# A change to a kernel

A Trainium2 kernel in raw Bass for eight cores. Each change is traced through the code before it is run; then its result is given, and at the end why.

## The inputs

From the reference program:

~~~python
kernel_name = 'mk_prb_d1_jaxref_1024_f0a4fb'
~~~

The reference program's inputs, by name, type and shape, before any split over the cores:

~~~text
L0_attn_x: float32 [2, 8192, 1024]
L0_attn_norm1_scale: float32 [1024]
L0_attn_norm2_scale: float32 [1024]
L0_attn_w_qkv: float32 [1024, 3072]
L0_attn_w_out: float32 [1024, 1024]
L0_attn_w_gate: float32 [1024, 1024]
L0_attn_b_gate: float32 [1024]
L0_attn_pos_bias: float32 [44, 16]
L0_attn_w_ffn_gate: float32 [1024, 2816]
L0_attn_w_ffn_up: float32 [1024, 2816]
L0_attn_w_ffn_down: float32 [2816, 1024]
L0_attn_offsets: int32 [44]
L0_ffn_w1_w: float32 [4096, 1024]
L0_ffn_w1_s: float32 [4096]
L0_ffn_w2_w: float32 [4096, 1024]
L0_ffn_w2_s: float32 [4096]
L0_ffn_h1_w: float32 [4096, 4096]
L0_ffn_h1_s: float32 [4096]
L0_ffn_h2_w: float32 [4096, 4096]
L0_ffn_h2_s: float32 [4096]
L0_ffn_w3_w: float32 [1024, 4096]
L0_ffn_w3_s: float32 [1024]
~~~

## The kernel

This version passes the check below. Parts that the changes do not touch are left out, as marked.

~~~python
from contextlib import ExitStack
import numpy as np
import ml_dtypes
import concourse.bass as bass
import concourse.mybir as mybir
from concourse.bass_utils import run_bass_kernel_spmd
F32 = mybir.dt.float32
BF16 = mybir.dt.bfloat16
AF = mybir.ActivationFunctionType
ALU = mybir.AluOpType
AX = mybir.AxisListType
BF = ml_dtypes.bfloat16
D = 1024
H = 16
NCORES = 8
OWN = 2048
FFA = 2816
FFH = 4096
QT_N = OWN // 128
NEG = -1.0e30
FORMS = ("B11", "B21", "B22", "T1", "T2", "T3", "T4")
ORDER = ("B11", "T1", "T2", "T3", "B21", "T4", "B22")
T_AT = {"T1": 1, "T3": 2, "T2": 3, "T4": 4}
QUARTER = {"A11": 0, "A12": 1, "A21": 2, "A22": 3}
DENSE = 128
GL = 384
C_G1, C_G2, C_S1, C_S2, C_H1, C_H2, C_S3, C_CV, C_TOK, C_TB, C_N = 0, 8, 16, 48, 80, 112, 144, 152, 156, 172, 173
def _runs(positions):
    runs = []
    i, n = 0, len(positions)
    while i < n:
        j = i + 1
        step = positions[j] - positions[i] if j < n else 1
        while j < n and positions[j] - positions[j - 1] == step:
            j += 1
        runs.append((i, step, j - i))
        i = j
    return runs
def _split(offsets):
    desc = sorted((int(o) for o in offsets), reverse=True)
    sparse = [o for o in desc if o > DENSE]
    return desc, sparse, [o for o in desc if o <= DENSE]
def build_nc(offsets):
    desc, sparse, dense = _split(offsets)
    NSP = len(sparse)
    assert NSP >= 1 and dense
    HALO = ((max(desc) + 511) // 512) * 512
    TOT = OWN + HALO
    NB = TOT // 512
    HB = HALO // 512
    nc = bass.Bass("TRN2", target_bir_lowering=False)
    def din(name, shape, dt=F32):
        return nc.dram_tensor(name, shape, dt, kind="ExternalInput")
    def dint(name, shape, dt):
        return nc.dram_tensor(name, shape, dt, kind="Internal")
# ... lines 56 to 69 left out
    out_t = nc.dram_tensor("out", [8, 128, OWN], F32, kind="ExternalOutput")
# ... lines 71 to 82 left out
    def sem(name):
        return ctx.enter_context(nc.semaphore(name))
    def sb(stack, name, shape, dt):
        return stack.enter_context(nc.sbuf_tensor(name, shape, dt))
    def ps(stack, name, shape, dt=F32):
        return stack.enter_context(nc.psum_tensor(name, shape, dt))
# ... lines 89 to 99 left out
    def cst(c, n=1):
        return s_cst[:, c:c + n]
# ... lines 102 to 201 left out
    R = [s_R0, s_R1]
# ... lines 203 to 217 left out
    p_S = ps(sp2, "p_S", [128, 1024])
    p_av = ps(sp2, "p_av", [128, 512])
    p_T = ps(sp2, "p_T", [128, 1024], BF16)
    sp2.close()
    p_o = [ps(sp1, f"p_o{i}", [128, 512]) for i in range(2)]
    p_sr = [ps(sp1, f"p_sr{i}", [128, 512]) for i in range(2)]
    sp1.close()
    pA, pB = p_f[0][:, 0:512], p_f[0][:, 512:1024]
    pXY = [p_f[1][:, 0:512], p_f[1][:, 512:1024]]
    q_cst, q_x, q_wm = sem("q_cst"), [sem(f"q_x{i}") for i in range(2)], [sem(f"q_wm{i}") for i in range(8)]
    q_bg, q_bsp = sem("q_bg"), sem("q_bsp")
    q_scat, q_gtab, q_grep = sem("q_scat"), sem("q_gtab"), sem("q_grep")
    q_xn = sem("q_xn")
    q_st = [sem(f"q_st{i}") for i in range(2)]
    q_b = [sem(f"q_b{i}") for i in range(9)]
    q_hs = [sem(f"q_hs{i}") for i in range(3)]
    q_xh = sem("q_xh")
    q_spA, q_spB = sem("q_spA"), sem("q_spB")
    q_F = {f: sem(f"q_F{f}") for f in FORMS}
    q_R0 = [sem(f"q_R0{i}") for i in range(4)]
    q_R1 = sem("q_R1")
    q_ksp = [sem(f"q_ksp{i}") for i in range(2)]
    q_qu = [sem(f"q_qu{i}") for i in range(2)]
    q_kv = [sem(f"q_kv{i}") for i in range(4)]
    q_gu = [sem(f"q_gu{i}") for i in range(2)]
    q_tab, q_gd, q_id = sem("q_tab"), sem("q_gd"), sem("q_id")
    q_xx = [sem(f"q_xx{i}") for i in range(2)]
    q_o1 = [sem(f"q_o1{i}") for i in range(2)]
    q_wo, q_gT, q_xnb, q_r1 = sem("q_wo"), [sem(f"q_gT{i}") for i in range(2)], sem("q_xnb"), sem("q_r1")
    q_fl = [sem(f"q_fl{i}") for i in range(2)]
    q_out = [sem(f"q_out{i}") for i in range(2)]
    t_stat, t_gm, t_f, t_h, t_p = sem("t_stat"), sem("t_gm"), sem("t_f"), sem("t_h"), sem("t_p")
    t_qk, t_av, t_o, t_sr = sem("t_qk"), sem("t_av"), sem("t_o"), sem("t_sr")
    t_tr, t_gt, t_pt = sem("t_tr"), sem("t_gt"), sem("t_pt")
    v_init, v_xb, v_var, v_apl, v_ga = sem("v_init"), sem("v_xb"), sem("v_var"), sem("v_apl"), sem("v_ga")
    v_f, v_e, v_s, v_t, v_p = sem("v_f"), sem("v_e"), sem("v_s"), sem("v_t"), sem("v_p")
    v_att, v_fix, v_fin = sem("v_att"), sem("v_fix"), sem("v_fin")
    v_r1, v_xn2, v_pre = sem("v_r1"), sem("v_xn2"), sem("v_pre")
    a_sq, a_m2, a_ln, a_ev, a_sig = sem("a_sq"), sem("a_m2"), sem("a_ln"), sem("a_ev"), sem("a_sig")
    a_f, a_h, a_p, a_psp, a_ex = sem("a_f"), sem("a_h"), sem("a_p"), sem("a_psp"), sem("a_ex")
    a_qk, a_gt, a_pt = sem("a_qk"), sem("a_gt"), sem("a_pt")
    a_rq, a_rr = sem("a_rq"), sem("a_rr")
    def own(b):
        return b >= HB
    apl_end = []
    n = 0
    for b in range(NB):
        n += 12 if own(b) else 10
        apl_end.append(n)
    gm_evac, gm_first = [], []
    na = nv = 0
    for b in range(NB):
        gm_first.append(len(gm_evac))
        for tt in range(4):
            for w in range(4 if own(b) else 2):
                for half in range(2):
                    if w < 3:
                        na += 1
                        gm_evac.append((a_ev, na))
                    else:
                        nv += 1
                        gm_evac.append((v_ga, nv))
    N_GM, N_EV, N_GA = len(gm_evac), na, nv
    def ev_before(b, tt):
        return 16 * min(b, HB) + 24 * max(0, b - HB) + (6 if own(b) else 4) * tt
    def ga_before(b, tt):
        return 8 * max(0, b - HB) + (2 * tt if own(b) else 0)
    NP = 64
    STEPS = []
    for r in range(2):
        STEPS += [("W", r, j) for j in range(16)] + [("H", r, i) for i in range(32)]
    first_point, n_points = [], 0
    for (kind, _, _) in STEPS:
        first_point.append(n_points)
        n_points += 4 if kind == "W" else 5
    NU = QT_N * 4
    base = [u * n_points // NU for u in range(NU)] + [n_points]
    att_v, att_t, att_a, att_s = {}, {}, {}, {}
    def put(table, point, what, u):
        table.setdefault(point, []).append((what, u))
    for u in range(NU):
        if u:
            put(att_v, base[u], "close", u - 1)
            put(att_t, base[u], "values", u - 1)
            put(att_t, base[u] + 3, "gT", u - 1)
            put(att_a, base[u] + 3, "gcopy", u - 1)
            put(att_s, base[u] + 4, "store", u - 1)
        put(att_v, base[u], "prod", u)
        put(att_t, base[u], "qkT", u)
        put(att_a, base[u], "qkcopy", u)
        put(att_t, base[u] + 1, "scores", u)
        put(att_v, base[u] + 1, "sums", u)
        if u + 1 < NU:
            put(att_s, base[u] + 2, "kvload", u + 1)
        put(att_v, base[u] + 2, "soft", u)
        put(att_a, base[u] + 2, "exps", u)
        put(att_v, base[u] + 4, "weigh", u)
        put(att_t, base[u] + 4, "PT", u)
        put(att_a, base[u] + 4, "ptcopy", u)
        put(att_v, base[u] + 5, "total", u)
        if u + 2 < NU:
            put(att_s, base[u] + 6, "load", u + 2)
        if u % 16 == 15 and u + 1 < NU:
            put(att_s, base[u] + 4, "table", u // 16 + 1)
    def n_qk(u):
        return 2 * u + (u + 15) // 16
    NV = 16
    sp_runs = _runs(sparse)
    def tg(r, oc, w):
        return 64 * r + 2 * oc + w + 1
    OFF = (0, 2)
    occ = [[] for _ in range(9)]
    landed = [0] * 9
    b_w12, free_w12, land_w12 = {}, {}, {}
    b_h, free_h, land_h = {}, {}, {}
    xh_blk, xh_free = [], []
    for r in range(2):
        x_blk = [(OFF[r] + 6 + n) % 9 for n in range(3)]
        xh_blk.append(x_blk)
        xh_free.append([occ[b] for b in x_blk])
        for b in x_blk:
            occ[b] = [(t_f, tg(r, 31, 1))]
        for oc in range(32):
            b = OFF[r] + oc % 6
            b_w12[r, oc], free_w12[r, oc] = b, occ[b]
            landed[b] += 16
            land_w12[r, oc] = (q_b[b], landed[b])
            occ[b] = [(t_f, tg(r, oc, 1))]
        for i in range(32):
            g = 32 * r + i
            gone = [("A11", [(t_h, 7 * g + 1), (v_s, 4 * g + 3)]), ("S1", [(t_h, 7 * g + 2), (v_s, 4 * g + 2)]),
                    ("S2", [(t_h, 7 * g + 3), (v_s, 4 * g + 4)]), ("A21", [(t_h, 7 * g + 4)]),
                    ("A22", [(t_h, 7 * g + 6)]), ("A12", [(t_h, 7 * g + 5), (v_s, 4 * g + 4)]),
                    ("S4", [(t_h, 7 * g + 7)])]
            for k, (what, free) in enumerate(gone):
                b = (OFF[r] + 7 * i + k) % 9
                b_h[g, what], free_h[g, what] = b, occ[b]
                if what[0] == "A":
                    landed[b] += 16
                    land_h[g, what] = (q_b[b], landed[b])
                occ[b] = free
    def a_out(g, what):
        last = g % 32 == 15
        return 5 * g + {"P1": 1, "C11": 2, "C22": 4 if last else 3, "C21": 3 if last else 4, "C12": 5}[what]
    def n_t(g):
        return 4 * (32 * (g // 32) + 16 + g % 32)
    spA, spB = {}, {}
    nA = nB = 0
    for g in range(NP):
        if g % 32 != 15:
            nA += 16
        spA[g] = nA
        if g % 32 < 15:
            nB += 16
        spB[g] = nB
    sched = []
    n_slab = 0
    for hf in range(2):
        for oc in range(8):
            sched.append(("w3", hf, oc, n_slab + oc))
        n_slab += 8
    for th in range(2):
        for oc in range(22):
            sched.append(("fg", th, oc, n_slab + oc // 2))
            sched.append(("fu", th, oc, n_slab + oc // 2))
        n_slab += 11
    for oc in range(8):
        for th in range(2):
            sched.append(("fd", th, oc, n_slab + oc))
    n_slab += 8
    evac = []
    na = nv = 0
    for (kind, _, _, _) in sched:
        if kind == "fg":
# ... lines 392 to 400 left out
    def done(kind, f, oc):
        return evac[G_of[(kind, f, oc)]][1]
    def tensor_prog(t):
# ... lines 404 to 451 left out
        def gT(u):
            t.wait_ge(v_fin, 2 * (u + 1))
            t.wait_ge(a_pt, u + 1)
            for c in range(2):
                mm = t.transpose(p_T[:, 768 + c * 128:768 + (c + 1) * 128], s_gd[:, c * 128:(c + 1) * 128], s_id[:, :])
            mm.then_inc(t_gt, 1)
        def scores(u):
            n = u + u // 16 + 1
            t.wait_ge(a_qk, n_qk(u + 1))
            if u:
                t.wait_ge(v_att, NV * (u - 1) + 5)
            for h in range(4):
                r0, ch = (h % 2) * 64, h // 2
                for j in range(2):
                    c0 = (h % 2) * 512 + ch * 256 + j * 128
                    mm = t.matmul(p_S[:, c0:c0 + 128], qT3[r0:r0 + 64, ch, :], kT3[(n - 1 + j) & 1][r0:r0 + 64, ch, :],
                                  start=True, stop=True, tile_position=(r0, 0))
            mm.then_inc(t_qk, 1)
        def PT(u):
            t.wait_ge(a_ex, 4 * (u + 1))
            t.wait_ge(a_qk, n_qk(u + 1))
            if u:
                t.wait_ge(a_gt, u)
            for c in range(8):
                mm = t.transpose(p_T[:, c * 128:(c + 1) * 128], s_P[:, c * 128:(c + 1) * 128], s_id[:, :])
            mm.then_inc(t_pt, 1)
        def values(u):
            n = u + u // 16 + 1
            t.wait_ge(a_pt, u + 1)
            if u:
                t.wait_ge(v_fin, 2 * (u - 1) + 1)
            for h in range(4):
                for j in range(2):
                    mm = t.matmul(p_av[:, h * 64:(h + 1) * 64], PT3[:, 2 * h + j, :],
                                  s_kvt[(n - 1 + j) & 3][:, 256 + h * 64:256 + (h + 1) * 64],
                                  start=(h == 0 and j == 0), stop=(h == 3 and j == 1))
            mm.then_inc(t_av, 1)
        def attend(point):
            for (what, u) in att_t.get(point, ()):
                if what == "qkT":
                    qkT(u)
                elif what == "scores":
                    scores(u)
                elif what == "PT":
                    PT(u)
                elif what == "values":
                    values(u)
                else:
                    gT(u)
        def up(r, oc, w):
            if w == 0:
                t.wait_ge(*land_w12[r, oc])
                if oc:
                    t.wait_ge(a_f, 32 * r + oc)
                elif r:
                    t.wait_ge(a_h, a_out(31, "C11"))
                    t.wait_ge(v_e, 5 * 31 + 4)
            elif oc:
                t.wait_ge(v_f, 2 * (32 * r + oc))
            elif r:
                t.wait_ge(v_e, 5 * 31 + 5)
            wt = blk[b_w12[r, oc]]
            for kc in range(8):
                xh = blk[xh_blk[r][kc // 2]] if kc < 6 else s_stB[:, :]
                for b in range(2):
                    c0 = (kc & 1) * 1024 + b * 512
                    mm = t.matmul(p_f[w][:, b * 512:(b + 1) * 512], wt[:, w * 1024 + kc * 128:w * 1024 + (kc + 1) * 128],
                                  xh[:, c0:c0 + 512], start=(kc == 0), stop=(kc == 7))
            mm.then_inc(t_f, 1)
# ... lines 521 to 535 left out
                        t.wait_ge(a_h, a_out(g - 1, "C" + form[1:]))
                    else:
                        t.wait_ge(v_t, n_t(g - 1) + T_AT[form])
                mm = t.matmul(bank, wt[:, j * 128:(j + 1) * 128], s_F[form][:, j * 512:(j + 1) * 512],
                              start=(start and j == 0), stop=(j == 15), skip_group_check=not start)
            mm.then_inc(t_h, 1)
        def pair(g, s):
            r, i = g // 32, g % 32
            X, Y = pXY[g & 1], pXY[1 - (g & 1)]
            p0 = first_point[s]
            attend(p0)
            t.wait_ge(*land_h[g, "A11"])
            if i:
                t.wait_ge(a_h, a_out(g - 1, "C11"))
            else:
                t.wait_ge(a_f, 32 * (r + 1))
            product(g, pA, "A11", "B11")
            attend(p0 + 1)
            t.wait_ge(v_s, 4 * g + 1)
            if i:
                t.wait_ge(v_e, 5 * (g - 1) + 2)
            else:
                t.wait_ge(v_f, 64 * (r + 1))
            product(g, X, "S1", "T1")
            t.wait_ge(v_s, 4 * g + 2)
            if i:
                t.wait_ge(v_e, 5 * (g - 1) + 4)
            product(g, pB, "S2", "T2")
            attend(p0 + 2)
            t.wait_ge(v_s, 4 * g + 3)
            if i:
                t.wait_ge(v_e, 5 * (g - 1) + 5)
            product(g, Y, "A21", "T3")
            attend(p0 + 3)
            t.wait_ge(*land_h[g, "A12"])
            t.wait_ge(a_h, a_out(g, "P1"))
            product(g, pA, "A12", "B21", start=False)
            t.wait_ge(*land_h[g, "A22"])
            t.wait_ge(v_e, 5 * g + 1)
            product(g, pB, "A22", "T4")
            attend(p0 + 4)
            t.wait_ge(v_s, 4 * g + 4)
            t.wait_ge(v_e, 5 * g + 3)
            product(g, X, "S4", "B22", start=False)
        def out_proj(b):
            t.wait_ge(q_gT[b & 1], 16 * (b // 2 + 1))
            if b == 0:
                t.wait_ge(q_wo, 16)
                t.wait_ge(v_fin, 2 * NU)
                t.wait_ge(a_gt, NU)
            for oc in range(8):
                oi = b * 8 + oc
                if oi >= 2:
                    t.wait_ge(v_r1, oi - 1)
                for kc in range(8):
                    mm = t.matmul(p_o[oi & 1][:, :], wo3[:, kc, oc * 128:(oc + 1) * 128], gT3[b & 1][:, kc, :],
                                  start=(kc == 0), stop=(kc == 7))
                mm.then_inc(t_o, 1)
        def norm2(b):
            t.wait_ge(a_rq, b + 1)
            if b >= 2:
                t.wait_ge(a_rr, 2 * (b - 2) + 1)
            for c in range(8):
                mm = t.matmul(p_sr[b & 1][:, :], s_ones[:, :], rq3[:, c, :], start=(c == 0), stop=(c == 7))
            mm.then_inc(t_sr, 1)
        t.wait_ge(*gm_evac[N_GM - 3])
        t.wait_ge(a_ev, N_EV)
        t.wait_ge(v_ga, N_GA)
        t.wait_ge(q_id, 16)
        for s, (kind, r, i) in enumerate(STEPS):
            if kind == "W":
                if i == 0:
                    t.wait_ge(q_xh, 64 * (r + 1))
                for n in range(4):
                    attend(first_point[s] + n)
                    up(r, 2 * i + n // 2, n & 1)
            else:
                pair(32 * r + i, s)
        values(NU - 1)
        gT(NU - 1)
        for G, (kind, f, oc, sl) in enumerate(sched):
            t.wait_ge(q_hs[(sl + 1) % 3], 16 * (sl // 3 + 1))
            if G == 0:
                t.wait_ge(a_h, a_out(NP - 1, "C11"))
                t.wait_ge(v_e, 5 * (NP - 1) + 4)
            elif G == 1:
                t.wait_ge(v_e, 5 * (NP - 1) + 5)
            else:
                t.wait_ge(*evac[G - 2])
            w = slab[(sl + 1) % 3]
            n_kc, w0 = {"w3": (32, 0), "fg": (8, (oc & 1) * 2048), "fu": (8, (oc & 1) * 2048 + 1024), "fd": (22, 0)}[kind]
            if kind == "fg" and oc == 0:
                t.wait_ge(v_xn2, 16 * (f + 1))
            if kind == "w3" and f == 1 and oc == 0:
                t.wait_ge(q_R1, 16)
            for kc in range(n_kc):
                if kind == "w3" and f == 0 and oc == 0 and kc % 8 == 0:
                    t.wait_ge(q_R0[kc // 8], 16)
                if oc == 0 and kind == "fd" and kc in (0, 21):
                    t.wait_ge(v_p, done("fu", f, 20 if kc == 0 else 21))
                for b in range(2):
                    if kind == "w3":
                        at = (kc // 2) * 2048 + ((1, 0), (2, 3))[kc & 1][b] * 512
                        src = R[f][:, at:at + 512]
                    elif kind == "fd":
                        src = hatt[:, kc, f * 1024 + b * 512:f * 1024 + (b + 1) * 512]
                    else:
                        src = xn23[:, kc, f * 1024 + b * 512:f * 1024 + (b + 1) * 512]
                    mm = t.matmul(p_f[G & 1][:, b * 512:(b + 1) * 512], w[:, w0 + kc * 128:w0 + (kc + 1) * 128], src,
                                  start=(kc == 0), stop=(kc == n_kc - 1))
            mm.then_inc(t_p, 1)
            if kind == "w3" and f == 1:
                (norm2 if oc & 1 else out_proj)(oc // 2)
    def vector_prog(v):
        v.memset(s_gpb[:, :], NEG).then_inc(v_init, 1)
        def cast(b):
            p = b & 1
            v.wait_ge(q_x[p], 16 * (b // 2 + 1))
            if b:
                v.wait_ge(t_stat, b)
            v.tensor_copy(s_xb[:, :], s_x32[p][:, :]).then_inc(v_xb, 1)
        def variance(b):
            v.wait_ge(t_stat, b + 1)
            v.wait_ge(a_m2, b + 1)
            if b:
                v.wait_ge(a_ln, 4 * b)
            v.tensor_sub(s_var[:, :], p_s2[b & 1][:, :], s_m2[:, :]).then_inc(v_var, 1)
            v.wait_ge(v_var, 2 * b + 1)
            v.tensor_scalar_max(s_var[:, :], s_var[:, :], 0.0).then_inc(v_var, 1)
        def center(b):
            p = b & 1
            for hh in range(2):
                cs = slice(4 * hh, 4 * hh + 4)
                v.tensor_sub(x323[p][:, cs, :], x323[p][:, cs, :],
                             p_s1[p][:, :].unsqueeze(1).broadcast_to((128, 4, 512))).then_inc(v_apl, 1)
        def scaled(b):
            p = b & 1
            n0 = apl_end[b - 1] if b else 0
            v.wait_ge(a_ln, 4 * (b + 1))
            if own(b):
                if b > HB:
                    v.wait_ge(q_xn, 16 * (b - HB))
                for hh in range(2):
                    cs = slice(4 * hh, 4 * hh + 4)
                    v.wait_ge(v_apl, n0 + hh + 1)
                    v.tensor_mul(xn3[:, cs, :], x323[p][:, cs, :],
                                 s_rstd[p][:, :].unsqueeze(1).broadcast_to((128, 4, 512))).then_inc(v_apl, 1)
            if b >= 2:
                v.wait_ge(t_gm, gm_first[b - 1])
# ... lines 685 to 690 left out
        def gates(b, tt):
            n0 = ga_before(b, tt)
            for half in range(2):
                v.wait_ge(t_gm, gm_first[b] + 8 * tt + 6 + half + 1)
                if n0 + half >= 2:
                    v.wait_ge(a_sig, n0 + half - 1)
                v.tensor_tensor(s_gt[half][:, :], p_gm[(gm_first[b] + 8 * tt + 6 + half) & 3][:, :],
                                s_bg[:, half * 512:(half + 1) * 512], ALU.add).then_inc(v_ga, 1)
# ... lines 699 to 718 left out
        def prod(u):
            i = u & 1
            if u == 0:
                v.wait_ge(q_bsp, 16)
                v.wait_ge(v_init, 3 + NSP)
            v.wait_ge(q_ksp[i], 16 * len(sp_runs) * (u // 2 + 1))
            v.wait_ge(q_qu[i], 16 * (u // 2 + 1))
            v.tensor_mul(prod3, ksp3[i][:, :, 0:256],
                         s_qu[i][:, :].unsqueeze(1).broadcast_to((128, NSP, 256))).then_inc(v_att, 1)
        def sums(u):
            qt, h4 = u % 16, u // 16
            n0 = NV * u
            v.wait_ge(v_att, n0 + 1)
            v.tensor_reduce(s_ssp[:, :], s_prod[:, :].rearrange("p (n d) -> p n d", d=64),
                            axis=AX.X, op=ALU.add).then_inc(v_att, 1)
            v.wait_ge(v_att, n0 + 2)
            v.tensor_add(ssp3, ssp3, bsp3[:, :, 4 * h4:4 * h4 + 4]).then_inc(v_att, 1)
            v.wait_ge(v_att, n0 + 3)
            v.tensor_add(ssp3, ssp3, mask3[:, qt, :].unsqueeze(2).broadcast_to((128, NSP, 4))).then_inc(v_att, 1)
# ... lines 738 to 759 left out
        def weigh(u):
            i = u & 1
            v.wait_ge(a_psp, u + 1)
            v.tensor_mul(prod4, ksp3[i][:, :, 256:512].rearrange("p o (h d) -> p o h d", h=4),
                         psp3.unsqueeze(3).broadcast_to((128, NSP, 4, 64))).then_inc(v_att, 1)
            v.tensor_reduce(s_ds[:, :], s_psp[:, :].rearrange("p (o h) -> p h o", o=NSP),
                            axis=AX.X, op=ALU.add).then_inc(v_att, 1)
        def total(u):
            n0 = NV * u
            v.wait_ge(v_att, n0 + 11)
# ... lines 770 to 781 left out
        def close(u):
            v.wait_ge(t_av, u + 1)
            v.wait_ge(v_att, NV * (u + 1))
            v.tensor_add(s_acc[:, :], p_av[:, 0:256], s_acc[:, :]).then_inc(v_fin, 1)
            if u:
                v.wait_ge(q_gd, 16 * u)
            v.wait_ge(v_fin, 2 * u + 1)
            v.tensor_mul(s_gd[:, :], s_acc[:, :], s_gr[:, :]).then_inc(v_fin, 1)
        def attend(point):
            for (what, u) in att_v.get(point, ()):
                if what == "prod":
                    prod(u)
                elif what == "sums":
                    sums(u)
                elif what == "soft":
                    soft(u)
                elif what == "weigh":
                    weigh(u)
                elif what == "total":
                    total(u)
                else:
                    close(u)
        def forms(n0, g11, g12, g21, g22, out):
            v.tensor_sub(out["T1"], g12, g11).then_inc(v_t, 1)
            v.tensor_sub(out["T3"], g22, g12).then_inc(v_t, 1)
            v.wait_ge(v_t, n0 + 1)
            v.tensor_sub(out["T2"], g22, out["T1"]).then_inc(v_t, 1)
            v.wait_ge(v_t, n0 + 3)
            v.tensor_sub(out["T4"], g21, out["T2"]).then_inc(v_t, 1)
        def in_place(i):
            return {f: s_F[f][:, i * 512:(i + 1) * 512] for f in FORMS}
        def gated(r, oc):
            v.wait_ge(t_f, tg(r, oc, 1))
            v.wait_ge(a_f, 32 * r + oc + 1)
            if r and oc == 0:
                v.wait_ge(q_spA, spA[31])
            F = in_place(oc // 2)
            for b in range(2):
                dst = F["B2" + "12"[b]] if oc & 1 else (tA["G12"] if b else F["B11"])
                v.scalar_tensor_tensor(dst, p_f[1][:, b * 512:(b + 1) * 512], cst(C_S2 + oc),
                                       si[oc & 1][:, b * 512:(b + 1) * 512], ALU.mult, ALU.mult).then_inc(v_f, 1)
        def forms_up(r, j):
            v.wait_ge(v_f, 2 * (32 * r + 2 * j + 1) + 2)
            F = in_place(j)
            forms(4 * (32 * r + j), F["B11"], tA["G12"], F["B21"], F["B22"], F)
        def forms_h(g):
            i = g % 32
            v.wait_ge(a_h, a_out(g, "C12"))
            if i < 15:
                if i:
                    v.wait_ge(q_spB, spB[g - 1])
                elif g:
                    v.wait_ge(q_spB, spB[g - 1])
                forms(n_t(g), tA["B11"], tA["G12"], tA["B21"], tA["B22"], tB)
            else:
                F = in_place(15)
                forms(n_t(g), F["B11"], tA["G12"], F["B21"], F["B22"], F)
        def release(waits):
            for (q, val) in waits:
                v.wait_ge(q, val)
        def sums_early(g):
            v.wait_ge(*land_h[g, "A21"])
            v.wait_ge(*land_h[g, "A22"])
            release(free_h[g, "S1"])
            v.tensor_add(blk[b_h[g, "S1"]], blk[b_h[g, "A21"]], blk[b_h[g, "A22"]]).then_inc(v_s, 1)
            v.wait_ge(*land_h[g, "A11"])
            release(free_h[g, "S2"])
            v.wait_ge(v_s, 4 * g + 1)
            v.tensor_sub(blk[b_h[g, "S2"]], blk[b_h[g, "S1"]], blk[b_h[g, "A11"]]).then_inc(v_s, 1)
            v.tensor_sub(blk[b_h[g, "A21"]], blk[b_h[g, "A11"]], blk[b_h[g, "A21"]]).then_inc(v_s, 1)
        def sum_late(g):
            v.wait_ge(*land_h[g, "A12"])
            release(free_h[g, "S4"])
            v.wait_ge(v_s, 4 * g + 2)
            v.tensor_sub(blk[b_h[g, "S4"]], blk[b_h[g, "A12"]], blk[b_h[g, "S2"]]).then_inc(v_s, 1)
        def last_out(g):
            v.wait_ge(t_h, 7 * g + 7)
            v.wait_ge(v_e, 5 * g + 3)
            v.tensor_add(t1, pXY[g & 1], t1).then_inc(v_e, 1)
        def pair(g, s):
            r, i = g // 32, g % 32
            X, Y = pXY[g & 1], pXY[1 - (g & 1)]
            p0 = first_point[s]
            if i:
                last_out(g - 1)
            attend(p0)
            if 0 < i <= 16:
                forms_h(g - 1)
            sum_late(g)
            attend(p0 + 1)
            v.wait_ge(t_h, 7 * g + 3)
            v.wait_ge(a_h, a_out(g, "P1"))
            v.tensor_add(t1, pB, t1).then_inc(v_e, 1)
            attend(p0 + 2)
            v.wait_ge(t_h, 7 * g + 4)
            v.wait_ge(v_e, 5 * g + 1)
            if i:
                v.wait_ge(a_h, a_out(g - 1, "C21"))
            v.tensor_add(t2, Y, t1).then_inc(v_e, 1)
            v.wait_ge(v_e, 5 * g + 2)
            if i:
                v.wait_ge(a_h, a_out(g - 1, "C22"))
            v.tensor_add(t3, X, t2).then_inc(v_e, 1)
            attend(p0 + 3)
            if i < 31:
                sums_early(g + 1)
            v.wait_ge(t_h, 7 * g + 6)
            v.tensor_add(t2, pB, t2).then_inc(v_e, 1)
            attend(p0 + 4)
            if i == 31:
                last_out(g)
        def residual(b):
            v.wait_ge(q_xnb, 16 * (b + 1))
            if b:
                v.wait_ge(q_r1, 16 * b)
                v.wait_ge(a_rq, b)
                v.wait_ge(v_xn2, 8 * b)
            for oc in range(8):
                oi = b * 8 + oc
                v.wait_ge(t_o, oi + 1)
                v.tensor_add(r13[:, oc, :], p_o[oi & 1][:, :], xnb3[:, oc, :]).then_inc(v_r1, 1)
        def norm2(b):
            v.wait_ge(a_rr, 2 * (b + 1))
            v.wait_ge(v_r1, 8 * (b + 1))
            for c in range(8):
                v.scalar_tensor_tensor(xn23[:, c, b * 512:(b + 1) * 512], r13[:, c, :], cst(C_G2 + c),
                                       s_rr[b & 1][:, :], ALU.mult, ALU.mult).then_inc(v_xn2, 1)
        def preadd(k):
            i = k & 1
            v.wait_ge(q_fl[i], 32 * (k // 2 + 1))
            v.tensor_add(s_rl[i][:, :], s_rl[i][:, :], s_ol[i][:, :]).then_inc(v_pre, 1)
        for s, (kind, r, i) in enumerate(STEPS):
            if kind == "W":
                for n in range(4):
                    attend(first_point[s] + n)
                    if n & 1:
                        gated(r, 2 * i + n // 2)
                forms_up(r, i)
                if i == 15:
                    sums_early(32 * r)
            else:
                pair(32 * r + i, s)
        close(NU - 1)
        n_w3 = n_fd = 0
        for G, (kind, f, oc, sl) in enumerate(sched):
            if kind == "w3":
                i = n_w3 & 1
                v.wait_ge(t_p, G + 1)
                v.wait_ge(q_xx[i], 16 * (n_w3 // 2 + 1))
                if n_w3 >= 2:
                    v.wait_ge(q_o1[i], 16 * (n_w3 // 2))
                v.scalar_tensor_tensor(s_oo[i][:, :], p_f[G & 1][:, :], cst(C_S3 + oc), s_xx[i][:, :],
                                       ALU.mult, ALU.add).then_inc(v_p, 1)
                n_w3 += 1
                if f == 1:
                    (norm2 if oc & 1 else residual)(oc // 2)
            elif kind == "fu":
                v.wait_ge(t_p, G + 1)
                v.wait_ge(a_p, done("fg", f, oc))
                hv = hatt[:, oc, f * 1024:(f + 1) * 1024]
                v.tensor_mul(hv, hv, p_f[G & 1][:, :]).then_inc(v_p, 1)
            elif kind == "fd":
                i = n_fd & 1
                preadd(n_fd)
                v.wait_ge(t_p, G + 1)
                if n_fd >= 2:
                    v.wait_ge(q_out[i], 16 * (n_fd // 2))
                v.wait_ge(v_pre, n_fd + 1)
                v.tensor_add(s_os[i][:, :], p_f[G & 1][:, :], s_rl[i][:, :]).then_inc(v_p, 1)
                n_fd += 1
    def scalar_prog(a):
        def square(b, q0, q1):
            p = b & 1
            if q0 == 0:
                a.wait_ge(q_x[p], 16 * (b // 2 + 1))
                if b:
                    a.wait_ge(t_stat, b)
            for q in range(q0, q1):
                a.activation(s_sq[:, q * 1024:(q + 1) * 1024], s_x32[p][:, q * 1024:(q + 1) * 1024],
                             AF.Square).then_inc(a_sq, 1)
        def rsqrts(b):
            p = b & 1
            a.wait_ge(t_stat, b + 1)
            if b:
                a.wait_ge(v_var, 2 * b)
            a.activation(s_m2[:, :], p_s1[p][:, :], AF.Square).then_inc(a_m2, 1)
            a.wait_ge(v_var, 2 * b + 2)
            if b >= 2:
                a.wait_ge(v_apl, apl_end[b - 2])
            a.activation(s_rstd[p][:, :], s_var[:, :], AF.Ln, bias=cst(C_CV)).then_inc(a_ln, 1)
            a.activation(s_ra[p][:, :], s_var[:, :], AF.Ln, bias=cst(C_CV + 1), scale=1.0 + 1.0e-6).then_inc(a_ln, 1)
            a.wait_ge(a_ln, 4 * b + 1)
            a.activation(s_rstd[p][:, :], s_rstd[p][:, :], AF.Exp, scale=-0.5).then_inc(a_ln, 1)
            a.wait_ge(a_ln, 4 * b + 2)
            a.activation(s_ra[p][:, :], s_ra[p][:, :], AF.Exp, scale=-0.5).then_inc(a_ln, 1)
        n_tile = [0]
        def evacuate(b, tt):
            k = n_tile[0]
            i = k & 1
            n_tile[0] += 1
            if k >= 2:
                a.wait_ge(q_st[i], store_count(k - 2))
            gi = gm_first[b] + (8 if own(b) else 4) * tt
            for w in range(3 if own(b) else 2):
                for half in range(2):
                    a.wait_ge(t_gm, gi + 1)
                    if w < 2:
                        a.activation(kv4[i][:, 2 * half:2 * half + 2, w, :],
                                     p_gm[gi & 3][:, :].rearrange("p (g e) -> p g e", g=2),
                                     AF.Copy).then_inc(a_ev, 1)
                    else:
# ... lines 993 to 1018 left out
        def exps(u):
            a.wait_ge(v_att, NV * u + 10)
            a.activation(s_psp[:, :], s_ss2[:, :], AF.Exp).then_inc(a_psp, 1)
            if u:
                a.wait_ge(t_pt, u)
            for h in range(4):
                hs = slice(h * 256, (h + 1) * 256)
                a.activation(s_P[:, hs], s_scr[:, hs], AF.Exp, bias=s_nm[:, h:h + 1],
                             accum_out=s_db[:, h:h + 1]).then_inc(a_ex, 1)
        def qkcopy(u):
            n = u + u // 16 + 1
            a.wait_ge(t_tr, u + 1)
            if u:
                a.wait_ge(t_qk, u)
            a.activation(s_qT[:, :], p_T[:, 0:256], AF.Copy).then_inc(a_qk, 1)
            a.activation(s_kT[n & 1][:, :], p_T[:, 256:512], AF.Copy).then_inc(a_qk, 1)
            if u % 16 == 0:
                a.activation(s_kT[(n - 1) & 1][:, :], p_T[:, 512:768], AF.Copy).then_inc(a_qk, 1)
        def gcopy(u):
            a.wait_ge(t_gt, u + 1)
            a.activation(s_gd[:, :], p_T[:, 768:1024], AF.Copy).then_inc(a_gt, 1)
        def ptcopy(u):
            a.wait_ge(t_pt, u + 1)
            if u:
                a.wait_ge(t_av, u)
            a.activation(s_PT[:, :], p_T[:, :], AF.Copy).then_inc(a_pt, 1)
        def attend(point):
            for (what, u) in att_a.get(point, ()):
                if what == "qkcopy":
                    qkcopy(u)
                elif what == "exps":
                    exps(u)
                elif what == "ptcopy":
                    ptcopy(u)
                else:
                    gcopy(u)
        def silu(r, oc):
            a.wait_ge(t_f, tg(r, oc, 0))
            n = 32 * r + oc
            if r and oc == 0:
                a.wait_ge(a_h, 5 * 32)
            if oc >= 2:
                a.wait_ge(v_f, 2 * (n - 1))
            a.activation(si[oc & 1], p_f[0][:, :], AF.Silu, scale=cst(C_S1 + oc)).then_inc(a_f, 1)
        def hidden(g, what, src):
            r, i = g // 32, g % 32
            col = (C_H1 if i < 16 else C_H2) + 2 * (i % 16) + (what[1] == "2")
            if what == "C12":
                dst = tA["G12"]
            elif i == 15:
                dst = s_F["B" + what[1:]][:, 15 * 512:16 * 512]
            else:
                dst = tA["B" + what[1:]]
            a.activation(dst, src, AF.Gelu, scale=cst(col)).then_inc(a_h, 1)
        def late(g):
            a.wait_ge(v_e, 5 * g + 5)
            hidden(g, "C12", t1)
        def pair(g, s):
            r, i = g // 32, g % 32
            p0 = first_point[s]
            if i:
                late(g - 1)
            attend(p0)
            a.wait_ge(t_h, 7 * g + 1)
            if i == 0:
                a.wait_ge(v_f, 64 * (r + 1))
            else:
                a.wait_ge(a_h, a_out(g - 1, "C12"))
            a.activation(t1, pA, AF.Copy).then_inc(a_h, 1)
            attend(p0 + 1)
            attend(p0 + 2)
            a.wait_ge(t_h, 7 * g + 5)
            if i:
                a.wait_ge(q_spA, spA[g - 1])
                if i <= 16:
                    a.wait_ge(v_t, n_t(g - 1) + 4)
            elif g:
                a.wait_ge(q_spA, spA[g - 1])
            hidden(g, "C11", pA)
            attend(p0 + 3)
            if i == 15:
                a.wait_ge(v_e, 5 * g + 4)
                hidden(g, "C21", t2)
                a.wait_ge(t_h, 7 * g + 7)
                hidden(g, "C22", t3)
            else:
                a.wait_ge(v_e, 5 * g + 3)
                hidden(g, "C22", t3)
                a.wait_ge(v_e, 5 * g + 4)
                hidden(g, "C21", t2)
            attend(p0 + 4)
            if i == 31:
                late(g)
        for s, (kind, r, i) in enumerate(STEPS):
            if kind == "W":
                for n in range(4):
                    attend(first_point[s] + n)
                    if n % 2 == 0:
                        silu(r, 2 * i + n // 2)
            else:
                pair(32 * r + i, s)
        gcopy(NU - 1)
        for G, (kind, f, oc, sl) in enumerate(sched):
            if kind == "w3" and f == 1 and oc % 2 == 0:
                b = oc // 2
                a.wait_ge(v_r1, 8 * (b + 1))
                if b:
                    a.wait_ge(t_sr, b)
                a.activation(s_rq[:, :], s_r1[:, :], AF.Square).then_inc(a_rq, 1)
            elif kind == "w3" and f == 1:
                b = oc // 2
                a.wait_ge(t_sr, b + 1)
                if b >= 2:
                    a.wait_ge(v_xn2, 8 * (b - 1))
                a.activation(s_rr[b & 1][:, :], p_sr[b & 1][:, :], AF.Ln, bias=cst(C_CV + 2)).then_inc(a_rr, 1)
                a.wait_ge(a_rr, 2 * b + 1)
                a.activation(s_rr[b & 1][:, :], s_rr[b & 1][:, :], AF.Exp, scale=-0.5).then_inc(a_rr, 1)
            elif kind == "fg":
                if f == 0 and oc == 0:
                    a.wait_ge(q_o1[0], 16 * 8)
                    a.wait_ge(q_o1[1], 16 * 8)
                a.wait_ge(t_p, G + 1)
                a.activation(hatt[:, oc, f * 1024:(f + 1) * 1024], p_f[G & 1][:, :], AF.Silu).then_inc(a_p, 1)
    tiles = [(b, tt) for b in range(NB) for tt in range(4)]
    def store_count(k):
        return 16 * sum(3 if own(tiles[j][0]) else 1 for j in range(k & 1, k + 1, 2))
    def gpsimd_prog(g):
        for i in range(8):
            g.dma_start(s_wm[i][:, :], wm_in.ap()[i]).then_inc(q_wm[i], 16)
        def up(r, oc):
            for (q, val) in free_w12[r, oc]:
                g.wait_ge(q, val)
            b = b_w12[r, oc]
            g.dma_start(blk[b], w12_in.ap()[oc]).then_inc(q_b[b], 16)
        def quarter(n, what):
            for (q, val) in free_h[n, what]:
                g.wait_ge(q, val)
            b = b_h[n, what]
            m = n % 32
            g.dma_start(blk[b], hq_in[m // 16].ap()[m % 16][QUARTER[what]]).then_inc(q_b[b], 16)
        for r in range(2):
            for oc in range(32):
                up(r, oc)
            for n in range(32 * r, 32 * r + 32):
                for what in ("A11", "A21", "A22", "A12") if n % 32 else ("A21", "A22", "A12", "A11"):
                    quarter(n, what)
        srcs = [(w3_in, i) for i in range(8)] * 2 + [(wf_in, i) for i in range(11)] * 2 + [(wd_in, i) for i in range(8)]
        for sl, (src, i) in enumerate(srcs):
            k = (sl + 1) % 3
            if sl >= 3:
                g.wait_ge(t_p, slab_last[sl - 3] + 1)
            else:
                for (q, val) in occ[2 * k] + occ[2 * k + 1]:
                    g.wait_ge(q, val)
            n = 22 * 128 if src is wd_in else 4096
            g.dma_start(slab[k][:, 0:n], src.ap()[i]).then_inc(q_hs[k], 16)
            if sl == 4:
                g.wait_ge(v_fin, 2 * NU)
                g.wait_ge(q_gd, 16 * NU)
                g.dma_start(s_wo[:, :], wout_in.ap()).then_inc(q_wo, 16)
    def sync_prog(s):
        def load_x(b):
            p = b & 1
            if b >= 2:
                s.wait_ge(v_apl, apl_end[b - 2])
                s.wait_ge(a_sq, 4 * (b - 1))
            s.dma_start(x323[p], x_in.ap()[b]).then_inc(q_x[p], 16)
        load_x(0)
        s.dma_start(s_cst[:, 0:C_N], cst_in.ap()).then_inc(q_cst, 16)
        s.dma_start(s_ones[:, :], ones_in.ap()).then_inc(q_cst, 16)
        load_x(1)
        s.wait_ge(v_init, 1)
        i0 = len(desc) - len(dense)
# ... lines 1192 to 1199 left out
        def store_tile(k):
            b, tt = tiles[k]
            i = k & 1
            r = (b * 4 + tt) * 128
            s.wait_ge(a_ev, ev_before(b, tt) + (6 if own(b) else 4))
            s.dma_start(d_kv.ap()[r:r + 128, :], s_kv[i][:, :]).then_inc(q_st[i], 16)
            if own(b):
                s.dma_start(d_q.ap()[r - HALO:r - HALO + 128, :], s_qs[i][:, :]).then_inc(q_st[i], 16)
                s.wait_ge(a_sig, ga_before(b, tt) + 2)
                s.dma_start(d_g.ap()[r - HALO:r - HALO + 128, :], s_gs[i][:, :]).then_inc(q_st[i], 16)
        def load_half(r):
            n = 0
            for b in xh_blk[r]:
                for (q, val) in xh_free[r][n // 2]:
                    s.wait_ge(q, val)
                s.dma_start(blk[b].rearrange("p (c t) -> p c t", c=2),
                            d_xn.ap().rearrange("c p t -> p c t")[:, n:n + 2, r * 1024:(r + 1) * 1024]).then_inc(q_xh, 16)
                n += 2
            s.dma_start(s_stB[:, :].rearrange("p (c t) -> p c t", c=2),
                        d_xn.ap().rearrange("c p t -> p c t")[:, n:n + 2, r * 1024:(r + 1) * 1024]).then_inc(q_xh, 16)
# ... lines 1220 to 1239 left out
        def tile_row(n):
            return HALO + (n % 17 - 1) * 128, n // 17
        def load(u):
            h4, qt = u // 16, u % 16
            i = u & 1
            r = HALO + qt * 128
            if u >= 2:
                s.wait_ge(v_att, NV * (u - 2) + 16)
                s.wait_ge(t_tr, u - 1)
            for (k, step, cnt) in sp_runs:
                src = bass.AP(d_kv, (r - sparse[k]) * 2048 + h4 * 512, [[2048, 128], [-step * 2048, cnt], [1, 512]])
                s.dma_start(ksp3[i][:, k:k + cnt, :], src).then_inc(q_ksp[i], 16)
            s.dma_start(s_qu[i][:, :], d_q.ap()[qt * 128:(qt + 1) * 128, h4 * 256:(h4 + 1) * 256]).then_inc(q_qu[i], 16)
            s.dma_start(s_gu[i][:, :], d_g.ap()[qt * 128:(qt + 1) * 128, h4 * 256:(h4 + 1) * 256]).then_inc(q_gu[i], 16)
        def kvload(u):
            if u >= 2:
                s.wait_ge(t_av, u - 1)
            n = u + u // 16 + 1
            for k in ((n - 1, n) if u % 16 == 0 else (n,)):
                r, h4 = tile_row(k)
                s.dma_start(s_kvt[k & 3][:, :], d_kv.ap()[r:r + 128, h4 * 512:(h4 + 1) * 512]).then_inc(q_kv[k & 3], 16)
        def table(h4):
            if h4:
                s.wait_ge(v_att, NV * (16 * h4 - 1) + 5)
            s.dma_start(tab3, bass.AP(d_grep, 4 * h4 * 128 * GL + 127,
                                      [[GL - 1, 128], [128 * GL, 4], [1, 256]])).then_inc(q_tab, 16)
        def store(u):
            qt, h4 = u % 16, u // 16
            s.wait_ge(a_gt, u + 1)
            s.dma_start(d_gT.ap().rearrange("c p t -> p c t")[:, 2 * h4:2 * h4 + 2, qt * 128:(qt + 1) * 128],
                        s_gd[:, :].rearrange("p (c t) -> p c t", c=2)).then_inc(q_gd, 16)
        def attend(point):
            for (what, u) in att_s.get(point, ()):
                if what == "load":
                    load(u)
                elif what == "kvload":
                    kvload(u)
                elif what == "table":
                    table(u)
                else:
                    store(u)
        def spill(g):
            r, i = g // 32, g % 32
            if i < 15:
                s.wait_ge(a_h, a_out(g, "C21"))
                dst = d_frm[r].ap().rearrange("f p (j t) -> p f j t", j=16)
                s.dma_start(dst[:, 0:3, i, :], s_stA[:, 512:2048].rearrange("p (f t) -> p f t", f=3)).then_inc(q_spA, 16)
                s.wait_ge(v_t, n_t(g) + 4)
                s.dma_start(dst[:, 3:7, i, :], s_stB[:, :].rearrange("p (f t) -> p f t", f=4)).then_inc(q_spB, 16)
            elif i > 15:
                s.wait_ge(a_h, a_out(g, "C12"))
                s.dma_start(d_hid[r].ap()[:, (i - 16) * 2048:(i - 15) * 2048], s_stA[:, :]).then_inc(q_spA, 16)
        def reload(r, k):
            g = 32 * r + 15
            f = ORDER[k]
            s.wait_ge(t_h, 7 * g + k + 1)
            if f[0] == "B":
                s.wait_ge(q_spA, spA[g])
            else:
                s.wait_ge(q_spB, spB[g])
            s.dma_start(s_F[f][:, 0:15 * 512], d_frm[r].ap()[FORMS.index(f)][:, 0:15 * 512]).then_inc(q_F[f], 16)
        def reload_h0(k):
            s.wait_ge(t_h, 7 * (NP - 1) + k + 1)
            s.dma_start(s_R0[:, k * 8192:(k + 1) * 8192], d_hid[0].ap()[:, k * 8192:(k + 1) * 8192]).then_inc(q_R0[k], 16)
        s.wait_ge(q_st[0], store_count(len(tiles) - 2))
        s.wait_ge(q_st[1], store_count(len(tiles) - 1))
        s.wait_ge(q_grep, 16 * H)
        s.wait_ge(v_ga, N_GA)
        s.dma_start(s_id[:, :], ident_in.ap()).then_inc(q_id, 16)
        table(0)
        load(0)
        kvload(0)
        load(1)
        for st, (kind, r, i) in enumerate(STEPS):
            p0 = first_point[st]
            n = 32 * r + i
            if kind == "W":
                attend(p0)
                if i == 0 and r:
                    spill(31)
                attend(p0 + 1)
                attend(p0 + 2)
                attend(p0 + 3)
            else:
                attend(p0)
                if i:
                    spill(n - 1)
                if i == 16:
                    reload(r, 5)
                    reload(r, 6)
                attend(p0 + 1)
                if i == 15:
                    reload(r, 0)
                elif n == NP - 1:
                    reload_h0(0)
                elif i == 31:
                    load_half(1)
                attend(p0 + 2)
                if i == 15:
                    reload(r, 1)
                    reload(r, 2)
                elif n == NP - 1:
                    reload_h0(1)
                    reload_h0(2)
                attend(p0 + 3)
                if i == 15:
                    reload(r, 3)
                elif n == NP - 1:
                    reload_h0(3)
                attend(p0 + 4)
                if i == 15:
                    reload(r, 4)
        spill(NP - 1)
        store(NU - 1)
        def last_matrix(hf):
            for oc in range(8):
                k = hf * 8 + oc
                i = k & 1
                if k >= 2:
                    s.wait_ge(v_p, done("w3", (k - 2) // 8, (k - 2) % 8))
                src = x_in.ap().rearrange("b p c t -> p c b t")[:, oc, HB + 2 * hf:HB + 2 * hf + 2, :]
                s.dma_start(s_xx[i][:, :].rearrange("p (b t) -> p b t", b=2), src).then_inc(q_xx[i], 16)
                if k == 0:
                    s.wait_ge(q_spA, spA[NP - 1])
                    s.dma_start(s_R1[:, :], d_hid[1].ap()).then_inc(q_R1, 16)
                    s.wait_ge(q_gd, 16 * NU)
                    load_gT(0)
                    load_gT(1)
                if k == 8:
                    s.wait_ge(t_p, 8)
                    load_xnb(0)
                if oc >= 1:
                    store_o1(k - 1)
                if hf == 1 and oc & 1:
                    b = oc // 2
                    s.wait_ge(v_r1, 8 * (b + 1))
                    s.dma_start(d_r1.ap().rearrange("c p t -> p c t")[:, :, b * 512:(b + 1) * 512], r13).then_inc(q_r1, 16)
                    if b < 3:
                        load_xnb(b + 1)
                        if b + 2 < 4:
                            load_gT(b + 2)
            store_o1(hf * 8 + 7)
        def store_o1(k):
            hf, oc = k // 8, k % 8
            s.wait_ge(v_p, done("w3", hf, oc))
            s.dma_start(d_o1.ap()[oc][:, hf * 1024:(hf + 1) * 1024], s_oo[k & 1][:, :]).then_inc(q_o1[k & 1], 16)
        def load_xnb(b):
            if b:
                s.wait_ge(v_r1, 8 * b)
            s.dma_start(xnb3, d_xn.ap().rearrange("c p t -> p c t")[:, :, b * 512:(b + 1) * 512]).then_inc(q_xnb, 16)
        def load_gT(b):
            if b >= 2:
                s.wait_ge(t_o, 8 * (b - 1))
            s.dma_start(gT3[b & 1], d_gT.ap().rearrange("c p t -> p c t")[:, :, b * 512:(b + 1) * 512]).then_inc(q_gT[b & 1], 16)
        s.wait_ge(t_h, 7 * NP)
        s.wait_ge(a_h, 5 * NP)
        s.wait_ge(v_att, NV * NU)
# ... lines 1397 to 1428 left out
_NC_CACHE = {}
def kernel(**inputs):
# ... lines 1431 to 1434 left out
    HALO = ((max(desc) + 511) // 512) * 512
    TOT = OWN + HALO
# ... lines 1437 to 1443 left out
    def f32(name):
        return np.asarray(inputs[name], dtype=np.float32)
    def con(a):
        return np.ascontiguousarray(a, dtype=np.float32)
    def cols(name):
        return f32(name).reshape(-1, 128).T
    def moving(w):
        return w.reshape(8, 128, -1, 512).transpose(2, 1, 0, 3).reshape(-1, 128, 8 * 512)
    def station(w_oi):
        o, i = w_oi.shape
        return w_oi.reshape(o // 128, 128, i // 128, 128).transpose(0, 3, 2, 1)
    def quarters(w_oi):
        w = station(w_oi).reshape(16, 2, 128, 16, 2, 128).transpose(0, 1, 4, 2, 3, 5)
        return w.reshape(16, 4, 128, 2048)
# ... lines 1458 to 1480 left out
    fixed = [cols("L0_attn_norm1_scale"), cols("L0_attn_norm2_scale"), cols("L0_ffn_w1_s"), cols("L0_ffn_w2_s"),
             cols("L0_ffn_h1_s"), cols("L0_ffn_h2_s"), cols("L0_ffn_w3_s"),
             np.tile(np.array([[1.0e-5, 1.0e-11, 1.0e-6, 0.0]], dtype=np.float32), (128, 1)),
# ... lines 1484 to 1505 left out
~~~

## The check

Each version is built for the chip and then run in the instruction-level simulator with its race detector on. The run must end, and the outputs must be finite and agree with the reference within bounds. A version can fail by a data race, a semaphore race, a deadlock, NaN or inf, wrong values, a read of memory that it has not written, or a refusal by the build. The simulator fills memory that was never written with NaN and refuses most reads of bytes that still belong to an earlier tile. The race detector takes semaphore waits and drains, with what follows from them, as order. Queue order serves between TensorE's matmuls and transposes, except in the row-tile case below; on another engine it does not order a compute instruction's write after an earlier compute instruction's read, whatever the distance. It also counts as data races, when nothing orders them, two engines on one PSUM bank and 32-partition quadrant, reads included; two matmuls from different row tiles of one tiling mode into one bank and quadrant; and two Pool instructions in which different Q7 cores both read or both write the same 16 partitions, the cores being counted from each operand's start partition. A wait on an engine's compute instruction covers its earlier compute instructions. Most reads of SBUF or PSUM bytes last written under another tensor's name are refused, padding included.

## Change 1, to the kernel above

~~~diff
--- before.py
+++ after.py
@@ -289,7 +289,7 @@
     first_point, n_points = [], 0
     for (kind, _, _) in STEPS:
         first_point.append(n_points)
-        n_points += 4 if kind == "W" else 5
+        n_points += 0 if kind == "W" else 5
     NU = QT_N * 4
     base = [u * n_points // NU for u in range(NU)] + [n_points]
     att_v, att_t, att_a, att_s = {}, {}, {}, {}
@@ -314,7 +314,7 @@
         put(att_v, base[u] + 4, "weigh", u)
         put(att_t, base[u] + 4, "PT", u)
         put(att_a, base[u] + 4, "ptcopy", u)
-        put(att_v, base[u] + 5, "total", u)
+        put(att_v, min(base[u] + 5, n_points - 1), "total", u)
         if u + 2 < NU:
             put(att_s, base[u] + 6, "load", u + 2)
         if u % 16 == 15 and u + 1 < NU:
@@ -607,7 +607,6 @@
                 if i == 0:
                     t.wait_ge(q_xh, 64 * (r + 1))
                 for n in range(4):
-                    attend(first_point[s] + n)
                     up(r, 2 * i + n // 2, n & 1)
             else:
                 pair(32 * r + i, s)
@@ -912,10 +911,8 @@
             v.tensor_add(s_rl[i][:, :], s_rl[i][:, :], s_ol[i][:, :]).then_inc(v_pre, 1)
         for s, (kind, r, i) in enumerate(STEPS):
             if kind == "W":
-                for n in range(4):
-                    attend(first_point[s] + n)
-                    if n & 1:
-                        gated(r, 2 * i + n // 2)
+                gated(r, 2 * i)
+                gated(r, 2 * i + 1)
                 forms_up(r, i)
                 if i == 15:
                     sums_early(32 * r)
@@ -1111,10 +1108,8 @@
                 late(g)
         for s, (kind, r, i) in enumerate(STEPS):
             if kind == "W":
-                for n in range(4):
-                    attend(first_point[s] + n)
-                    if n % 2 == 0:
-                        silu(r, 2 * i + n // 2)
+                silu(r, 2 * i)
+                silu(r, 2 * i + 1)
             else:
                 pair(32 * r + i, s)
         gcopy(NU - 1)
@@ -1314,12 +1309,8 @@
             p0 = first_point[st]
             n = 32 * r + i
             if kind == "W":
-                attend(p0)
                 if i == 0 and r:
                     spill(31)
-                attend(p0 + 1)
-                attend(p0 + 2)
-                attend(p0 + 3)
             else:
                 attend(p0)
                 if i:
~~~

### Trace

1. Hunks in order.
   - `n_points += 0 if kind == "W" else 5` changes `first_point`, `base` and all attention tables.
   - `total` goes to `min(base[u] + 5, n_points - 1)`.
   - The tensor W loop loses `attend` and keeps `up` (p_f banks, t_f).
   - The vector W loop becomes `gated(r, 2 * i)`, `gated(r, 2 * i + 1)` (v_f, s_F, `tA["G12"]`).
   - The scalar W loop becomes `silu(r, 2 * i)`, `silu(r, 2 * i + 1)` (si, a_f).
   - The sync W step keeps only `spill(31)`.

2. Points. There are 64 H steps, so n_points is 320; before it was 32·4 + 64·5 = 448. NU = 64 gives `base[u]` = 5u, formerly 7u. `first_point` is 0 for the first 16 W steps, 5g for pair g, and 160 for the second W group, shared with pair 32. Unit u therefore begins exactly at pair u.

3. Is every point visited once? Pair g calls `attend(p0)` to `attend(p0 + 4)` on all four programs, which covers 0..319. The W steps visit nothing, so sharing 0 and 160 does no double work. Highest keys: `total` of u=63 would be 320 and is clamped to 319; `load` stops at u=61, point 311; `values`, `gT`, `close`, `gcopy` and `store` of unit 63 remain explicit after the loops. No unit is dropped or repeated.

4. Order within a key on vector. At 5u, `total(u-1)` was inserted in iteration u-1, then `close(u-1)` and `prod(u)` in iteration u. At 319, `weigh(63)` is inserted before `total(63)`. Each engine's attention sequence is thus unchanged; only sync moves `load(u+1)` from before point 7u to point 5u+1, past the first point of unit u.

5. Does `close` directly behind `total` race? `v.wait_ge(v_att, NV * (u + 1))` waits for all 16 increments of the unit, so s_acc and s_gr are complete. That same wait precedes `prod(u+1)`, which overwrites s_prod, so the earlier reads of s_prod are finished. `total(63)` behind `weigh(63)` starts with `v.wait_ge(v_att, n0 + 11)`, the multiply of `weigh`. The rest of `total` is left out; before the change the pair also ran with no wait between them where they fell on points n=0 and n=1 of a W step (vector had nothing between those two). The VectorE page of the Trainium skill says its drain does not make a same-engine read-after-write safe, so these explicit waits are what count.

6. Does the later `load` starve or cycle? `load(u+1)` at sync 5u+1 waits for v_att NV·(u-1)+16 and t_tr u. `total(u-1)` is at vector 5u and `qkT(u-1)` at tensor 5u-5. Its consumers `prod(u+1)` and `qkT(u+1)` are at 5u+5. For u=1: `load(2)` at point 6 waits v_att 16 from `total(0)` at point 5; `prod(2)` is at 10. For u=62: `load(63)` at 311, needed at 315. Buffer i is overwritten only after its old unit's last v_att increment, so ksp, qu and gu stay protected, and a q_ksp value cannot mix two loads.

7. One middle pair, u=g=20, for deadlock.
   - Vector: `last_out(19)`, needing t_h 140 from the end of tensor pair 19. Scalar: `late(19)` on v_e 100.
   - Vector point 100: `total(19)`, `close(19)` on t_av 20 and q_gd 304. `values(19)` is at tensor 100 and needs a_pt 20, made at scalar 99; `store(18)` is at sync 99. `prod(20)` needs `load(20)`, issued at sync 96.
   - Tensor 101: `scores` needs a_qk from scalar 100 and v_att from the soft stage of unit 19.
   - Scalar 102: `exps(20)` needs v_att NV·20+10 from vector 102. Vector first needs t_h 143, whose product lies before tensor 102.
   - Tensor 103: `gT(19)` needs v_fin 40. Scalar `hidden` C11 needs t_h 145, after it, then `gcopy(19)`.
   - Tensor 104: `PT(20)` needs a_ex 84 and a_gt 20, both already issued by scalar. Sync 104: `store(19)` on a_gt 20.
   Each edge points to something earlier in its producer's stream.

8. Spills and reloads. `spill(n-1)` sits after sync `attend(p0)`, which is now empty, and before `load`; scalar C11 of pair g needs its q_spA. Sync's earlier waits in pair g-1 end with `store(u-2)`, on a_gt from scalar p0+3 of that pair. At i=15, `reload(r,0)` follows `load` and needs only t_h 7g+1, which comes after tensor `attend(p0)`. `table` at 5u+4, u=15, waits v_att NV·15+5, from the soft stage at 5u+2. No cycle appears.

9. p_T is one bank (1024 BF16, 2 KiB). `qkT(u)` follows `values(u-1)`, which waits a_pt u, so the ptcopy read is over. `gT(u-1)` at 5u+3 follows `scores(u)`, which waits a_qk, so the qkcopy reads are over. `PT(u)` waits a_gt u. p_av: `t.wait_ge(v_fin, 2 * (u - 1) + 1)`. The body of `qkT` is left out, but its neighbours keep their order.

10. Did the W code lean on attention waits? First `up`: tensor has waited a_ev, v_ga and q_id. Sync issues the s_id load after waiting q_st and q_grep, so t_f carries those to scalar and vector before si and s_F are written.
    `up` w=0 waits a_f and w=1 waits v_f. `silu` at oc ≥ 2 waits v_f before rewriting si. `gated(r, 2j)` rewrites G12 after the previous `forms_up`: T4's wait on v_t n0+3 covers T1 and T3, the two readers of G12.

11. The half boundary. At r=1, `up(1,0,0)` waits a_out(31,"C11") and v_e 159; w=1 waits v_e 160. `silu` waits a_h 160, `gated` t_f and q_spA spA[31]. `spill(31)` is still issued in sync's first W step of r=1, on a_h C12 from `late(31)`. `load_half(1)` stays in pair 31. Every wait belonging to the FFN remains.

12. The end. `values(63)` needs a_pt 64 from scalar 319. `close(63)` needs t_av 64 and q_gd 16·63 from `store(62)` at sync 319; `gT(63)` needs v_fin 128, then come `gcopy(63)` and `store(63)`. All counts (NV·NU, 2·NU) are unchanged.

13. Weighing. The change is a consistent re-timing: attention moves wholly into the H pairs with per-engine order kept. The riskiest item is the later `load(u+2)` with `total(u)` moved onto the next unit's first point; it is closed by `s.wait_ge(v_att, NV * (u - 2) + 16)` and by `close`'s wait on v_att. What remains is doubt over left-out bodies such as `soft`, `total` and `qkT`. The forecast is a pass.

Verdict before the run: it passes the check (chance of passing: 87 in 100).

### Result

The version passed the check. It also gave the right result on a Trainium2 chip.

## Why change 1 passed

A near version deadlocked:

~~~text
DeadlockException: Deadlock detected!
simulate(): machine quiescent with 5 timeline(s) still parked — deadlock:
  Core 0: DVE is stuck at I-24095 (EventSemaphore, just before kernel.py:784): v_att (Sem194) is 1020 and must be >= 1024. Everything found on this core that adds to it has run; DVE I-24090 (TensorReduce, kernel.py:764) is the last in program order.
  Core 0: PE is stuck at I-14893 (EventSemaphore, just before kernel.py:456): v_fin (Sem196) is 126 and must be >= 128. DVE I-24096 (TensorTensor, kernel.py:784) would add 1, but comes 1 instruction after I-24095, where DVE is stuck; 1 more instruction would add to it.
[cut]
~~~

From that version to this one:

~~~diff
--- before.py
+++ after.py
@@ -315,5 +315,5 @@
         put(att_t, base[u] + 4, "PT", u)
         put(att_a, base[u] + 4, "ptcopy", u)
-        put(att_v, base[u] + 5, "total", u)
+        put(att_v, min(base[u] + 5, n_points - 1), "total", u)
         if u + 2 < NU:
             put(att_s, base[u] + 6, "load", u + 2)
~~~

The easiest thing to lose was the last softmax total. With W steps giving no points, n_points is 64·5 = 320 and `base[63]` is 315. Pair 63 calls `attend` at 315 to 319 and nothing visits 320. The near version's `put(att_v, base[u] + 5, "total", u)` files `total(63)` under 320, so it is never emitted.

The message fits. After 63 full units v_att is 1008; unit 63 adds 12, ending with the TensorReduce of `weigh`, giving 1020. `close(63)` waits `NV * (u + 1)` = 1024; the missing 4 belong to `total`, whose body is partly left out. The two v_fin increments of `close(63)` never come, so PE's `gT(63)` sits at 126 of 128.

`min(base[u] + 5, n_points - 1)` files it under 319. `weigh(63)` was put there first, so the emitted order is weigh, total, then the explicit `close(NU - 1)`. In the kernel before the change `base[63]` was 441 and the key 446, below 448, so no clamp was needed. The deciding rule comes from the code: a table entry runs only if `attend` is called with its key. The other entries keep their per-engine order and waits.

The trace in hindsight. The forecast was right. Step 3 decided it: the key 320, clamped to 319, and the other final keys in range; steps 4 and 12 add the order and the closing counts.

Step 8 has two false phrases. `reload(r,0)` "needs only t_h 7g+1": it also runs `s.wait_ge(q_spA, spA[g])`, met by spills issued earlier on sync. Sync's waits in pair g-1 "end with `store(u-2)`": in pair 15, `table(1)` and `reload(r, 4)` follow `store(14)`, and both wait. Neither changes the verdict.

Steps 5, 7, 8 and 9 rest partly on the left-out bodies of `total`, `soft` and `qkT`. The pass settles those doubts for this version in the simulator, and the chip run gave the right result.

To carry over. When a change shrinks the number of points in a table-driven schedule, recompute the last unit's largest key and check that the engine whose table holds that key still visits it, since later waits on any engine may count that unit's increments.
